# A change to a kernel

A Trainium2 kernel in raw Bass. Each change is traced through the code before it is run; then its result is given, and at the end why.

## The inputs

From the reference program:

~~~python
kernel_name = 'mk_adaln_d1_jaxref_r8_e93e4c'
_drawn_inputs = setup_inputs
def setup_inputs(seed: int=0):
    np.random.seed(seed)
    _w = jnp.asarray
    def _L0_attn_setup():
        import jax, jax.numpy as jnp
        import numpy as np
        B, T, D = (4, 512, 128)
        EPS = 1e-06
        key = jax.random.key(seed)
        ks = jax.random.split(key, 9)
        s = 0.02
        f32 = jnp.float32
        return {'x_seq': jax.random.normal(ks[0], (B, T, D), f32), 'W_q': jax.random.normal(ks[1], (D, D), f32) * s, 'b_q': jax.random.normal(ks[2], (D,), f32) * s, 'W_k': jax.random.normal(ks[3], (D, D), f32) * s, 'b_k': jax.random.normal(ks[4], (D,), f32) * s, 'W_v': jax.random.normal(ks[5], (D, D), f32) * s, 'b_v': jax.random.normal(ks[6], (D,), f32) * s, 'W_a': jax.random.normal(ks[7], (D, D), f32) * s, 'b_a': jax.random.normal(ks[8], (D,), f32) * s}
    _L0_attn_in = _L0_attn_setup()
    def _L0_ffn_setup():
        import jax, jax.numpy as jnp
        import numpy as np
        B, S, D, H, E, K = (4, 128, 128, 256, 8, 2)
        key = jax.random.key(seed)
        ks = jax.random.split(key, 5)
        s = 0.02
        return {'x': jax.random.normal(ks[0], (B, S, D), jnp.float32), 'W1': jax.random.normal(ks[1], (E, H, D), jnp.float32) * s, 'b1': jnp.zeros((E, H), jnp.float32), 'W2': jax.random.normal(ks[2], (E, D, H), jnp.float32) * s, 'b2': jnp.zeros((E, D), jnp.float32), 'Wg': jax.random.normal(ks[3], (E, D), jnp.float32) * s, 'bg': jnp.zeros((E,), jnp.float32)}
    _L0_ffn_in = _L0_ffn_setup()
    _L0_c = _w((lambda *s: np.random.randn(*s).astype(np.float32) * 0.05)(16, 128))
    _L0_wmod = _w((lambda *s: np.random.randn(*s).astype(np.float32) * 0.05)(128, 6 * 128) * 128 ** (-0.5))
    _d = {'L0_attn_x_seq': _L0_attn_in['x_seq'], 'L0_attn_W_q': _L0_attn_in['W_q'], 'L0_attn_b_q': _L0_attn_in['b_q'], 'L0_attn_W_k': _L0_attn_in['W_k'], 'L0_attn_b_k': _L0_attn_in['b_k'], 'L0_attn_W_v': _L0_attn_in['W_v'], 'L0_attn_b_v': _L0_attn_in['b_v'], 'L0_attn_W_a': _L0_attn_in['W_a'], 'L0_attn_b_a': _L0_attn_in['b_a'], 'L0_ffn_W1': _L0_ffn_in['W1'], 'L0_ffn_b1': _L0_ffn_in['b1'], 'L0_ffn_W2': _L0_ffn_in['W2'], 'L0_ffn_b2': _L0_ffn_in['b2'], 'L0_ffn_Wg': _L0_ffn_in['Wg'], 'L0_ffn_bg': _L0_ffn_in['bg'], 'L0_c': _L0_c, 'L0_wmod': _L0_wmod}
    _x0 = _d['L0_attn_x_seq']
    _d['L0_attn_x_seq'] = jax.random.normal(jax.random.fold_in(jax.random.key(seed), 1), (16, 256, 128), dtype=_x0.dtype)
    del _x0
    return _d
def setup_inputs(seed=0):
    import zlib
    import numpy as np
    out = dict(_drawn_inputs(seed))
    spreads = {'L0_ffn_b1': (0.0, 0.8), 'L0_ffn_b2': (0.0, 0.456), 'L0_ffn_bg': (0.0, 0.717)}
    factors = {'L0_attn_W_q': 8.0,
     'L0_attn_b_q': 48.165,
     'L0_attn_W_k': 8.0,
     'L0_attn_b_k': 60.669,
     'L0_attn_W_v': 6.253,
     'L0_attn_b_v': 8.0,
     'L0_attn_W_a': 8.0,
     'L0_attn_b_a': 8.0,
     'L0_ffn_W1': 7.168,
     'L0_ffn_W2': 5.469,
     'L0_ffn_Wg': 3.318}
    for name, (base, spread) in spreads.items():
        noise = np.random.default_rng([zlib.crc32(name.encode()), seed]).standard_normal(out[name].shape)
        drawn = base * np.exp(spread * noise) if base else spread * noise
        out[name] = jnp.asarray(drawn.astype(out[name].dtype))
    for name, factor in factors.items():
        out[name] = (out[name] * factor).astype(out[name].dtype)
    return out
~~~

## The kernel

This version passes the check below. Parts that the changes do not touch are left out, as marked.

~~~python
from contextlib import ExitStack
import concourse.bass as bass
from concourse import mybir
F32 = mybir.dt.float32
F32R = mybir.dt.float32r
ALU = mybir.AluOpType
ACT = mybir.ActivationFunctionType
AX = mybir.AxisListType
P = 128
B, S, D = 16, 256, 128
E, H = 8, 256
HB = H // P
T = B * S
TG = 4 * P
G = T // TG
J = TG // P
BG = TG // S
JB = S // P
VW = D + 4
SEQUENCES = [slice(b * S, (b + 1) * S) for b in range(BG)]
WARM_START, WARM_SPLIT, WARM_DECAY, WARM_MASK, WARM_NORM, WARM_H2, WARM_H2_LOW = 13, 6, 8, 8, 40, 8, 3
COLUMNS = B + 3 + E * HB + E
SC = S + P
LN_EPS = 1e-5
DEN_EPS = 1e-6
LOG_EPS = 1e-6
A_LEAST = -69.0
G_LEAST = 0.25
def adaln_block(nc, x, w_att, columns, rows, w1t, w2t, b2, wmod, out, gate_rows):
    ctx = ExitStack()
    with ctx:
        def sb(name, shape, dt=F32):
            return ctx.enter_context(nc.sbuf_tensor(name, shape, dt))
        def sem(name):
            return ctx.enter_context(nc.semaphore(name))
        x_all = sb("x_all", [P, G * J, D])
        gates = sb("gates", [P, B, 2, D])
        mod = sb("mod", [P, 4, B])
        watt = sb("watt", [P, 4, D])
        watt_hi = sb("watt_hi", [P, 3, D], F32R)
        watt_lo = sb("watt_lo", [P, 3, D], F32R)
        w1 = sb("w1", [P, E * H])
        w1_hi = sb("w1_hi", [P, E * H], F32R)
        w1_lo = sb("w1_lo", [P, E * H], F32R)
        w2 = sb("w2", [P, E, HB, D])
        column_data = sb("column_data", [P, COLUMNS])
        row_data = sb("row_data", [P, D + E])
        c_in, bqka, b1, wg = (column_data[:, i:j] for i, j in ((0, B), (B, B + 3), (B + 3, B + 3 + E * HB),
                                                                (B + 3 + E * HB, COLUMNS)))
        bv, bgate = row_data[:, 0:D], row_data[:, D:D + E]
        b2d = sb("b2d", [P, J, D])
        b2_halves = sb("b2_halves", [P, J, D], F32R)
        ident = sb("ident", [P, P])
        causal = sb("causal", [P, SC])
        before = sb("before", [P, E, E])
        half_power = sb("half_power", [P, J])
        carrier = sb("carrier", [P, 1])
        log_bias = sb("log_bias", [P, 1])
        c_exp = sb("c_exp", [P, B])
        c_den = sb("c_den", [P, B])
# ... lines 61 to 113 left out
        comb_halves = sb("comb_halves", [P, 2, J, 2, E])
        combT = sb("combT", [P, P], F32R)
        relu = sb("relu", [P, 2, HB, TG])
        acc = sb("acc", [P, J, D])
        scaled = sb("scaled", [P, J, D])
        def bank(name):
            return ctx.enter_context(nc.psum_tensor(name, [P, 512], F32))
        z_ps = [bank("z0"), bank("z1")]
        y_ps = [bank("y0"), bank("y1")]
        bank_a, bank_b, bank_c, bank_d = bank("bank_a"), bank("bank_b"), bank("bank_c"), bank("bank_d")
        def halves_of(ps):
            return [ps[:, b * S:(b + 1) * S] for b in range(BG)]
        FIRST_XN1 = [bank_a[:, 0:S], bank_c[:, 0:S]]
        FIRST_A = [bank_b[:, 0:S], y_ps[1][:, 0:S]]
        FIRST_XN2 = [bank_b[:, 0:S], bank_c[:, 0:S]]
        def needed(g, b, apart):
            return BG * g + (b + 1 if apart else BG)
        in_columns, in_rows, in_wmod_a, in_wmod_b, in_x0, in_watt, in_b2, in_w1, in_w2, in_rest = (
            sem(n) for n in ("in_columns", "in_rows", "in_wmod_a", "in_wmod_b", "in_x0", "in_watt", "in_b2", "in_w1", "in_w2", "in_rest"))
        ident_made, pool_step, pool_const, b2_zero, v_ones = (sem(n) for n in ("ident_made", "pool_step", "pool_const", "b2_zero", "v_ones"))
        c_exp_done, silu_done, mod_mm, gate_mm, mod_ready, g_taken, gate_step, g_ready, g_stored, g_loaded = (
            sem(n) for n in ("c_exp_done", "silu_done", "mod_mm", "gate_mm", "mod_ready", "g_taken", "gate_step", "g_ready",
                             "g_stored", "g_loaded"))
        g0_loaded = sem("g0_loaded")
        watt_split, w1_high, w1_split, once_step = sem("watt_split"), sem("w1_high"), sem("w1_split"), sem("once_step")
        var1, rstd1, xn1, xn1_T, h1_act, h1_split = (
            sem(n) for n in ("var1", "rstd1", "xn1", "xn1_T", "h1_act", "h1_split"))
        a_mm, k_mm, q_mm, v_mm = sem("a_mm"), sem("k_mm"), sem("q_mm"), sem("v_mm")
        a_clamped, a_exp_done, a_logs, log_g_done, decay_done = (
            sem(n) for n in ("a_clamped", "a_exp_done", "a_logs", "log_g_done", "decay_done"))
        k_done, q_done, v_done, wk_done = sem("k_done"), sem("q_done"), sem("v_done"), sem("wk_done")
        s_mm, s_masked, av_mm = sem("s_mm"), sem("s_masked"), sem("av_mm")
        var2, rstd2, xn2, xn2_T, h2_act, h2_split = (
            sem(n) for n in ("var2", "rstd2", "xn2", "xn2_T", "h2_act", "h2_split"))
        logits_mm, gap_done, gap_exp, comb_done, comb_T, combT_done, b2_mm = (
            sem(n) for n in ("logits_mm", "gap_done", "gap_exp", "comb_done", "comb_T", "combT_done", "b2_mm"))
        z_mm, relu_done, y_mm, acc_step, acc_free, result, stored = (
            sem(n) for n in ("z_mm", "relu_done", "y_mm", "acc_step", "acc_free", "result", "stored"))
        mod_taken, mod_late, v_gated, x2_kept, norm_step = (sem(n) for n in ("mod_taken", "mod_late", "v_gated", "x2_kept", "norm_step"))
        in_x1, halved, b2_split, last_rows, last_step = (
            sem(n) for n in ("in_x1", "halved", "b2_split", "last_rows", "last_step"))
        att_step, route_step, rank_done, comb1_done = (
            sem(n) for n in ("att_step", "route_step", "rank_done", "comb1_done"))
        B2_AFTER = 5
        ACC_STEPS = E * J + 1
        def acc_steps(e):
            return (e + 1) * J + (e > B2_AFTER)
        x_dram = x.rearrange("(n p) d -> p n d", p=P)
        out_dram = out.rearrange("(n p) d -> p n d", p=P)
        def split_w1_low(engine, i):
            cols = slice(i * E * H // 4, (i + 1) * E * H // 4)
            engine.tensor_tensor(w1_lo[:, cols], w1[:, cols], w1_hi[:, cols].bitcast(F32),
                                 ALU.subtract).then_inc(w1_split, 1)
        block = ctx.enter_context(nc.Block())
        @block.sync
        def _(sp):
            sp.dma_start(x_all[:, 0:J, :], x_dram[:, 0:J, :]).then_inc(in_x0, 16)
            sp.dma_start(watt[:].rearrange("p m n -> p (m n)"), w_att).then_inc(in_watt, 16)
            sp.dma_start(x_all[:, J:2 * J, :], x_dram[:, J:2 * J, :]).then_inc(in_x1, 16)
            sp.dma_start(w1[:], w1t).then_inc(in_w1, 16)
            sp.dma_start(w2[:].rearrange("p e h n -> p (e h n)"), w2t).then_inc(in_w2, 16)
            sp.wait_ge(b2_zero, 1)
            for j in range(J):
                for row in (2 * E * j, P // 2 + 2 * E * j):
                    sp.dma_start(b2d[row:row + 2 * E, j, :], b2).then_inc(in_b2, 16)
            sp.wait_ge(g_ready, 1)
            sp.dma_start(gate_rows, g_out[:]).then_inc(g_stored, 16)
            sp.wait_ge(g_stored, 16)
            for some, loaded in ((slice(0, BG), g0_loaded), (slice(BG, B), g_loaded)):
                sp.dma_start(gates[:, some].rearrange("p b m n -> p (b m n)"),
                             gate_rows[some, :].rearrange("b n -> (b n)").partition_broadcast(P)).then_inc(loaded, 16)
                if some.start == 0:
                    sp.dma_start(x_all[:, 2 * J:G * J, :], x_dram[:, 2 * J:G * J, :]).then_inc(in_rest, 16)
            with sp.Fori(0, G - 1) as g:
                sp.wait_ge(result, g + 1)
                sp.dma_start(out_dram[:, bass.ts(g, J), :], x_all[:, bass.ts(g, J), :]).then_inc(stored, 16)
            for b in range(BG):
                rows = slice((G - 1) * J + b * JB, (G - 1) * J + (b + 1) * JB)
                sp.wait_ge(last_rows, b + 1)
                sp.dma_start(out_dram[:, rows, :], x_all[:, rows, :]).then_inc(stored, 16)
            sp.wait_ge(stored, 16 * (G - 1 + BG))
        @block.gpsimd
        def _(pool):
            nc.gpsimd.memset(ident[:], 1.0).then_inc(pool_step, 1)
            pool.wait_ge(pool_step, 1)
            nc.gpsimd.affine_select(out=ident[:], in_=ident[:], compare_op=ALU.is_equal, fill=0.0, base=0,
                                    pattern=[[1, P]], channel_multiplier=-1).then_inc(ident_made, 1)
            nc.gpsimd.memset(causal[:], 1.0).then_inc(pool_step, 1)
            nc.gpsimd.memset(before[:], 1.0).then_inc(pool_step, 1)
            nc.gpsimd.memset(half_power[:], -0.5).then_inc(pool_const, 1)
            nc.gpsimd.memset(log_bias[:], 1.0 + LOG_EPS).then_inc(pool_const, 1)
            nc.gpsimd.memset(v[:], 1.0).then_inc(v_ones, 1)
            nc.gpsimd.memset(scaled[:], 0.0).then_inc(acc_free, 1)
            nc.gpsimd.memset(b2d[:], 0.0).then_inc(b2_zero, 1)
            pool.wait_ge(pool_step, 3)
            for first in (0, S):
                nc.gpsimd.affine_select(out=causal[:, first:first + P], in_=causal[:, first:first + P],
                                        compare_op=ALU.is_ge, fill=0.0, base=0,
                                        pattern=[[1, P]], channel_multiplier=-1).then_inc(pool_const, 1)
            nc.gpsimd.affine_select(out=before[:], in_=before[:], compare_op=ALU.is_gt, fill=0.0, base=0,
                                    pattern=[[1, E], [-1, E]], channel_multiplier=0).then_inc(pool_const, 1)
            def rstd_of(g, var, var_ready, parts, power, rstd_done):
                for i in range(parts):
                    tiles = slice(i * J // parts, (i + 1) * J // parts)
                    pool.wait_ge(var_ready, parts * g + i + 1)
                    nc.gpsimd.tensor_tensor(power[:, tiles], var[:, tiles], half_power[:, tiles],
                                            ALU.pow).then_inc(rstd_done, 1)
            def gate_of(g, which):
                return gates[:, bass.ts(g, BG), which, :].unsqueeze(2).to_broadcast([P, BG, JB, D])
            def gate_v(g):
                for b in range(BG):
                    pool.wait_ge(v_done, BG * g + b + 1)
                    rows = v[:, b * JB:(b + 1) * JB, 0:D]
                    nc.gpsimd.tensor_tensor(rows, rows, gates[:, g * BG + b, 0, :].unsqueeze(1).to_broadcast([P, JB, D]),
                                            ALU.mult).then_inc(v_gated, 1)
            def finish(g):
                pool.wait_ge(x2_kept, g + 1)
                pool.wait_ge(acc_step, ACC_STEPS * (g + 1))
                nc.gpsimd.tensor_tensor(scaled[:].rearrange("p (b j) d -> p b j d", b=BG),
                                        acc[:].rearrange("p (b j) d -> p b j d", b=BG), gate_of(g, 1),
                                        ALU.mult).then_inc(acc_free, 1)
                pool.wait_ge(acc_free, g + 2)
                nc.gpsimd.tensor_tensor(x_all[:, bass.ts(g, J), :], scaled[:], x_all[:, bass.ts(g, J), :],
                                        ALU.add).then_inc(result, 1)
                pool.wait_ge(result, g + 1)
            def experts(g, following, preparing):
                if following:
                    gate_v(g + 1)
                if preparing:
                    rstd_of(g + 2, var_in, var1, 1, rstd_in, rstd1)
                if following:
                    rstd_of(g + 1, var_eps, var2, BG, rstd, rstd2)
                if following:
                    finish(g)
            pool.wait_ge(pool_const, 5)
            rstd_of(0, var_in, var1, 1, rstd_in, rstd1)
            pool.wait_ge(g0_loaded, 16)
            gate_v(0)
            rstd_of(1, var_in, var1, 1, rstd_in, rstd1)
            pool.wait_ge(w1_high, 1)
            split_w1_low(nc.gpsimd, 1)
            split_w1_low(nc.gpsimd, 2)
            rstd_of(0, var_eps, var2, BG, rstd, rstd2)
            split_w1_low(nc.gpsimd, 3)
            pool.wait_ge(g_loaded, 16)
            with pool.Fori(0, G - 2) as g:
                experts(g, True, True)
            experts(G - 2, True, False)
        @block.scalar
        def _(act):
            act.dma_start(column_data[:], columns).then_inc(in_columns, 16)
            act.dma_start(wm[:, 0:2, :].rearrange("p m n -> p (m n)"), wmod[:, 0:2 * D]).then_inc(in_wmod_a, 16)
            act.dma_start(wm[:, 2:6, :].rearrange("p m n -> p (m n)"), wmod[:, 2 * D:6 * D]).then_inc(in_wmod_b, 16)
            nc.scalar.preload_act_table_set("natural_log_exp_and_others")
            act.dma_start(row_data[:], rows.partition_broadcast(P)).then_inc(in_rows, 16)
            act.wait_ge(in_columns, 16)
            nc.scalar.activation(c_exp[:], c_in, ACT.Exp, scale=-1.0).then_inc(c_exp_done, 1)
            def modulate(g, dst, ready, places, apart, shift, done):
                for b in range(BG):
                    act.wait_ge(ready, needed(g, b, apart))
                    nc.scalar.activation(dst[:, b * S:(b + 1) * S], places[b], ACT.Identity,
                                         scale=mod_now[:, shift + 1, b:b + 1],
                                         bias=mod_now[:, shift, b:b + 1]).then_inc(done, 1)
            def h1_of(g, places, apart=False):
                act.wait_ge(mod_taken, g + 1)
                modulate(g, h1, xn1_T, places, apart, 0, h1_act)
            def a_of(g):
                for b, cols in enumerate(SEQUENCES):
                    act.wait_ge(a_clamped, BG * g + b + 1)
                    nc.scalar.activation(a_exp[:, cols], a_in[:, cols], ACT.Exp, scale=-1.0).then_inc(a_exp_done, 1)
                for b, cols in enumerate(SEQUENCES):
                    act.wait_ge(a_exp_done, BG * g + b + 1)
                    nc.scalar.activation(a_up[:, cols], a_exp[:, cols], ACT.Ln, scale=LOG_EPS,
                                         bias=log_bias[:]).then_inc(a_logs, 1)
                    nc.scalar.activation(a_down[:, cols], a_exp[:, cols], ACT.Ln, scale=1.0, bias=1.0).then_inc(a_logs, 1)
            def k_of(g):
                act.wait_ge(k_mm, g + 1)
                nc.scalar.activation(kT[:], bank_c[:], ACT.Relu, bias=bqka[:, 1:2]).then_inc(k_done, 1)
            def q_of(g):
                act.wait_ge(q_mm, g + 1)
                nc.scalar.activation(qT[:], bank_d[:], ACT.Relu, bias=bqka[:, 0:1]).then_inc(q_done, 1)
            def decay_of(g):
                for b, cols in enumerate(SEQUENCES):
                    act.wait_ge(log_g_done, BG * g + b + 1)
                    nc.scalar.activation(decay[:, cols], log_g[:, cols], ACT.Exp).then_inc(decay_done, 1)
            def h2_of(g, places, apart=False):
                modulate(g, h2, xn2_T, places, apart, 2, h2_act)
                nc.scalar.copy(x_all[:, bass.ts(g, J), :], x2[:]).then_inc(x2_kept, 1)
            def gap_of(g):
                act.wait_ge(gap_done, g + 1)
                nc.scalar.activation(p_gap[:], gap[:], ACT.Exp).then_inc(gap_exp, 1)
            def relu_of(g, e):
                for hb in range(HB):
                    act.wait_ge(z_mm, HB * (E * g + e) + hb + 1)
                    nc.scalar.activation(relu[:, e % 2, hb, :], z_ps[hb][:], ACT.Relu,
                                         bias=b1[:, HB * e + hb:HB * e + hb + 1]).then_inc(relu_done, 1)
            def experts(g, following):
                for e in range(E):
                    relu_of(g, e)
                    if e == 0:
                        gap_of(g)
                        if following:
                            h1_of(g + 1, halves_of(bank_a))
                    if following and e == 2:
                        a_of(g + 1)
                        k_of(g + 1)
                    if following and e == 3:
                        q_of(g + 1)
                        decay_of(g + 1)
                    if following and e == E - 1:
                        h2_of(g + 1, halves_of(bank_b))
# ... lines 325 to 331 left out
            act.wait_ge(in_w1, 16)
            nc.scalar.copy(w1_hi[:], w1[:]).then_inc(w1_high, 1)
            act.wait_ge(mod_late, 1)
            h2_of(0, FIRST_XN2, True)
# ... lines 336 to 338 left out
        ATT_STEPS = 3 * J + 3 * BG
        NORM_STEPS = 2 * J
        ROUTE_STEPS = J + 9
        @block.vector
        def _(dve):
            once = [0]
            def after_once(instruction):
                once[0] += 1
                instruction.then_inc(once_step, 1)
                dve.wait_ge(once_step, once[0])
            att_count, route_count = [0], [0]
            def att_signal(instruction):
                att_count[0] += 1
                instruction.then_inc(att_step, 1)
            def att_wait(g):
                dve.wait_ge(att_step, ATT_STEPS * g + att_count[0])
            def att_hold(g):
                att_wait(g)
                nc.vector.memset(carrier[:], 0.0)
            def route_signal(instruction):
                route_count[0] += 1
                instruction.then_inc(route_step, 1)
            def route_wait(g):
                dve.wait_ge(route_step, ROUTE_STEPS * g + route_count[0])
            def normalise(g, rows, at, mean_var, power, rstd_ready, parts, dst, done):
                for j in range(J):
                    if j % (J // parts) == 0:
                        dve.wait_ge(rstd_ready, parts * g + j * parts // J + 1)
                    nc.vector.tensor_scalar(dst[:, j, :], rows[:, at + j, :], mean_var[:, j, 0:1], power[:, j:j + 1],
                                            ALU.subtract, ALU.mult).then_inc(done, 1)
            def measure_in(g):
                for j in range(J):
                    nc.vector.bn_stats(stats_in[:, j, :], x_all[:, g * J + j, :]).then_inc(norm_step, 1)
                dve.wait_ge(norm_step, NORM_STEPS * g + J)
                nc.vector.memset(carrier[:], 0.0)
                for j in range(J):
                    nc.vector.bn_aggr(mv_in[:, j, :], stats_in[:, j, :]).then_inc(norm_step, 1)
                dve.wait_ge(norm_step, NORM_STEPS * (g + 1))
                nc.vector.tensor_scalar_add(var_in[:], mv_in[:, :, 1], LN_EPS).then_inc(var1, 1)
            def normalise_in(g):
                normalise(g, x_all, g * J, mv_in, rstd_in, rstd1, 1, xn_in, xn1)
            def take_mod(g):
                nc.vector.tensor_copy(mod_now[:], mod[:, :, bass.ts(g, BG)]).then_inc(mod_taken, 1)
            def split_h1(g):
                att_count[0] = 0
                for b, cols in enumerate(SEQUENCES):
                    dve.wait_ge(h1_act, BG * g + b + 1)
                    att_signal(nc.vector.tensor_copy(h1_hi[:, cols], h1[:, cols]))
                    att_wait(g)
                    nc.vector.tensor_tensor(h1_lo[:, cols], h1[:, cols], h1_hi[:, cols].bitcast(F32),
                                            ALU.subtract).then_inc(h1_split, 1)
            def clamp_a(g, places, apart=False):
                for b, cols in enumerate(SEQUENCES):
                    dve.wait_ge(a_mm, needed(g, b, apart))
                    nc.vector.tensor_scalar(a_in[:, cols], places[b], bqka[:, 2:3], A_LEAST, ALU.add,
                                            ALU.max).then_inc(a_clamped, 1)
            def v_of(g):
                dve.wait_ge(v_mm, g + 1)
                for b in range(BG):
                    rows = slice(b * JB, (b + 1) * JB)
                    nc.vector.tensor_tensor(v[:, rows, 0:D], bank_a[:].rearrange("p (j d) -> p j d", j=J)[:, rows, :],
                                            bv.unsqueeze(1).to_broadcast([P, JB, D]), ALU.add).then_inc(v_done, 1)
            def sum_logs(g):
                for b in range(BG):
                    dve.wait_ge(a_logs, 2 * (BG * g + b + 1))
                    back = slice(b * S + S - 1, b * S - 1 if b else None, -1)
                    nc.vector.tensor_tensor_scan(log_g[:, back], a_up[:, back], a_down[:, back], 0.0,
                                                 ALU.add, ALU.subtract).then_inc(log_g_done, 1)
            def decay_k(g):
                dve.wait_ge(k_done, g + 1)
                for b, cols in enumerate(SEQUENCES):
                    dve.wait_ge(decay_done, BG * g + b + 1)
                    nc.vector.tensor_tensor(wkT[:, cols], kT[:, cols], decay[:, cols], ALU.mult).then_inc(wk_done, 1)
            def mask_scores(g):
                for b, ps in enumerate((bank_b, bank_c)):
                    dve.wait_ge(s_mm, BG * g + b + 1)
                    nc.vector.tensor_tensor(scores[:, b, :], ps[:, 0:SC], causal[:], ALU.mult).then_inc(s_masked, 1)
            def add_attention(g):
                if not isinstance(g, int) or g > 0:
                    dve.wait_ge(x2_kept, g)
                x2_step = []
                for b, ps in enumerate((bank_d, bank_a)):
                    tiles = slice(b * JB, (b + 1) * JB)
                    dve.wait_ge(av_mm, BG * g + b + 1)
                    att_signal(nc.vector.tensor_scalar_add(
                        den[:, tiles], ps[:].rearrange("p (j n) -> p j n", j=JB)[:, :, D], DEN_EPS))
                    att_wait(g)
                    att_signal(nc.vector.reciprocal(rden[:, tiles], den[:, tiles]))
                    att_wait(g)
                    for j in range(JB):
                        t = b * JB + j
                        att_signal(nc.vector.scalar_tensor_tensor(
                            out=x2[:, t, :], in0=ps[:, j * S:j * S + D], scalar=rden[:, t:t + 1],
                            in1=x_all[:, g * J + t, :], op0=ALU.mult, op1=ALU.add))
                        x2_step.append(att_count[0])
                for b in range(BG):
                    tiles = slice(b * JB, (b + 1) * JB)
                    for j in range(b * JB, (b + 1) * JB):
                        dve.wait_ge(att_step, ATT_STEPS * g + x2_step[j])
                        att_signal(nc.vector.bn_stats(stats[:, j, :], x2[:, j, :]))
                    att_hold(g)
                    for j in range(b * JB, (b + 1) * JB):
                        att_signal(nc.vector.bn_aggr(mv[:, j, :], stats[:, j, :]))
                    att_wait(g)
                    nc.vector.tensor_scalar_add(var_eps[:, tiles], mv[:, tiles, 1], LN_EPS).then_inc(var2, 1)
                assert att_count[0] == ATT_STEPS, att_count
            def normalise_x2(g):
                normalise(g, x2, 0, mv, rstd, rstd2, BG, xn, xn2)
            def split_h2(g):
                for b, cols in enumerate(SEQUENCES):
                    dve.wait_ge(h2_act, BG * g + b + 1)
                    nc.vector.tensor_copy(h2_hi[:, cols], h2[:, cols]).then_inc(h2_split, 1)
                    dve.wait_ge(h2_split, 2 * (BG * g + b) + 1)
                    nc.vector.tensor_tensor(h2_lo[:, cols], h2[:, cols], h2_hi[:, cols].bitcast(F32),
                                            ALU.subtract).then_inc(h2_split, 1)
            def route(g):
                route_count[0] = 0
# ... lines 456 to 464 left out
                route_wait(g)
                nc.vector.tensor_tensor(gap[:], top[:, :, 1], top[:, :, 0], ALU.subtract).then_inc(gap_done, 1)
                route_signal(nc.vector.tensor_tensor(
                    equal[:], equal[:], before[:].unsqueeze(1).to_broadcast([P, J, E, E]), ALU.mult))
# ... lines 469 to 491 left out
            def split_comb(g):
                nc.vector.tensor_copy(comb_hi[:], comb[:]).then_inc(halved, 1)
                dve.wait_ge(halved, 3 * g + 1)
                hi, whole = (c.unsqueeze(1).to_broadcast([P, 2, J, E]) for c in (comb_hi[:].bitcast(F32), comb[:]))
                nc.vector.tensor_copy(comb_halves[:, :, :, 0, :], hi).then_inc(halved, 1)
                nc.vector.tensor_tensor(comb_halves[:, :, :, 1, :], whole, hi, ALU.subtract).then_inc(halved, 1)
            def copy_combT(g):
                dve.wait_ge(comb_T, g + 1)
                nc.vector.tensor_copy(combT[:], bank_c[:, 0:P]).then_inc(combT_done, 1)
# ... lines 501 to 518 left out
            def add_b2(g):
                dve.wait_ge(b2_mm, g + 1)
                dve.wait_ge(acc_step, ACC_STEPS * g + acc_steps(B2_AFTER))
                nc.vector.tensor_tensor(acc[:].rearrange("p j d -> p (j d)"), bank_c[:],
                                        acc[:].rearrange("p j d -> p (j d)"), ALU.add).then_inc(acc_step, 1)
            def experts(g, following, preparing):
                if following:
                    take_mod(g + 1)
                route(g)
                if following:
                    split_h1(g + 1)
                add_expert(g, 0)
                if following:
                    clamp_a(g + 1, halves_of(bank_b))
                add_expert(g, 1)
                if following:
                    v_of(g + 1)
                if preparing:
                    measure_in(g + 2)
                if following:
                    sum_logs(g + 1)
                if preparing:
                    normalise_in(g + 2)
                if following:
                    decay_k(g + 1)
                add_expert(g, 2)
                dve.wait_ge(comb_done, g + 1)
                split_comb(g)
                if following:
                    mask_scores(g + 1)
                add_expert(g, 3)
                if following:
                    add_attention(g + 1)
                add_expert(g, 4)
                if following:
                    normalise_x2(g + 1)
                copy_combT(g)
                add_expert(g, 5)
                add_b2(g)
                if following:
                    split_h2(g + 1)
                add_expert(g, 6)
                add_expert(g, 7)
            def finish_last():
# ... lines 563 to 566 left out
                for b in range(BG):
                    rows = slice(b * JB, (b + 1) * JB)
                    both = slice(g * J + b * JB, g * J + (b + 1) * JB)
                    dve.wait_ge(acc_step, ACC_STEPS * g + acc_steps(E - 1) - J + (b + 1) * JB)
                    nc.vector.tensor_tensor(scaled[:, rows, :], acc[:, rows, :],
                                            gates[:, g * BG + b, 1, :].unsqueeze(1).to_broadcast([P, JB, D]),
                                            ALU.mult).then_inc(last_step, 1)
                    dve.wait_ge(last_step, b + 1)
                    nc.vector.tensor_tensor(x_all[:, both, :], scaled[:, rows, :], x_all[:, both, :],
                                            ALU.add).then_inc(last_rows, 1)
            def take_modulation(i):
                dve.wait_ge(mod_mm, i + 1)
                mod_ps = z_ps[0][:, 2 * i * B:2 * (i + 1) * B].rearrange("p (m b) -> p m b", m=2)
                nc.vector.tensor_copy(mod[:, 2 * i, :], mod_ps[:, 0, :]).then_inc(mod_ready, 1)
                nc.vector.tensor_scalar_add(mod[:, 2 * i + 1, :], mod_ps[:, 1, :], 1.0).then_inc(mod_ready, 1)
                dve.wait_ge(mod_ready, 2 * (i + 1))
            dve.wait_ge(in_x0, 16)
            measure_in(0)
            dve.wait_ge(c_exp_done, 1)
            after_once(nc.vector.tensor_scalar_add(c_den[:], c_exp[:], 1.0))
            after_once(nc.vector.reciprocal(c_rec[:], c_den[:]))
            nc.vector.tensor_tensor(c_silu[:], c_in, c_rec[:], ALU.mult).then_inc(silu_done, 1)
            normalise_in(0)
            take_modulation(0)
            nc.vector.tensor_copy(mod_now[:, 0:2, :], mod[:, 0:2, 0:BG]).then_inc(mod_taken, 1)
            dve.wait_ge(in_watt, 16)
            after_once(nc.vector.tensor_copy(watt_hi[:], watt[:, 0:3, :]))
            nc.vector.tensor_tensor(watt_lo[:], watt[:, 0:3, :], watt_hi[:].bitcast(F32),
                                    ALU.subtract).then_inc(watt_split, 1)
            split_h1(0)
            dve.wait_ge(g_taken, 2)
            nc.vector.tensor_scalar(g_sign[:], g_raw[:], 0.0, 2.0, ALU.is_ge, ALU.mult).then_inc(gate_step, 1)
            nc.vector.tensor_scalar_max(g_mag[:], g_abs[:], G_LEAST).then_inc(gate_step, 1)
            dve.wait_ge(gate_step, 2)
            nc.vector.scalar_tensor_tensor(out=g_out[:], in0=g_sign[:], scalar=-1.0, in1=g_mag[:],
                                           op0=ALU.add, op1=ALU.mult).then_inc(g_ready, 1)
            clamp_a(0, FIRST_A, True)
            take_modulation(1)
            nc.vector.tensor_copy(mod_now[:, 2:4, :], mod[:, 2:4, 0:BG]).then_inc(mod_late, 1)
            dve.wait_ge(k_mm, 1)
            nc.vector.tensor_scalar(kT[:], bank_c[:], bqka[:, 1:2], 0.0, ALU.add, ALU.max).then_inc(k_done, 1)
            dve.wait_ge(q_mm, 1)
            nc.vector.tensor_scalar(qT[:], bank_d[:], bqka[:, 0:1], 0.0, ALU.add, ALU.max).then_inc(q_done, 1)
            sum_logs(0)
            decay_k(0)
            dve.wait_ge(in_rows, 16)
            dve.wait_ge(v_ones, 1)
            v_of(0)
            dve.wait_ge(pool_const, 5)
            mask_scores(0)
            dve.wait_ge(in_x1, 16)
            measure_in(1)
            add_attention(0)
            normalise_x2(0)
            dve.wait_ge(w1_high, 1)
            split_w1_low(nc.vector, 0)
            normalise_in(1)
            split_h2(0)
            dve.wait_ge(in_b2, 16 * 2 * J)
            after_once(nc.vector.tensor_copy(b2_halves[:], b2d[:]))
            nc.vector.tensor_tensor(b2_halves[P // 2:], b2d[P // 2:], b2_halves[P // 2:].bitcast(F32),
                                    ALU.subtract).then_inc(b2_split, 1)
            dve.wait_ge(in_rest, 16)
            with dve.Fori(0, G - 2) as g:
                experts(g, True, True)
            experts(G - 2, True, False)
            experts(G - 1, False, False)
            finish_last()
        @block.tensor
        def _(pe):
            def mm(dst, lhsT, rhs, start=True, stop=True):
                return nc.tensor.matmul(dst, lhsT, rhs, start=start, stop=stop)
            def in_halves(dst, w_hi, w_lo, m_hi, m_lo):
                mm(dst, w_hi, m_hi, stop=False)
                mm(dst, w_hi, m_lo, start=False, stop=False)
                return mm(dst, w_lo, m_hi, start=False)
            def transpose_rows(g, rows, ready, places, done):
                for b in range(BG):
                    pe.wait_ge(ready, J * g + (b + 1) * JB)
                    for j in range(JB):
                        last = nc.tensor.transpose(places[b][:, j * P:(j + 1) * P], rows[:, b * JB + j, :], ident[:])
                    last.then_inc(done, 1)
            def a_and_k(g, places):
                for b in range(BG):
                    cols = slice(b * S, (b + 1) * S)
                    pe.wait_ge(h1_split, BG * g + b + 1)
                    in_halves(places[b], watt_hi[:, 2, :], watt_lo[:, 2, :], h1_hi[:, cols], h1_lo[:, cols]).then_inc(a_mm, 1)
                in_halves(bank_c[:], watt_hi[:, 1, :], watt_lo[:, 1, :], h1_hi[:], h1_lo[:]).then_inc(k_mm, 1)
            def v_of(g):
                for j in range(J):
                    last = mm(bank_a[:, j * D:(j + 1) * D], h1[:, j * P:(j + 1) * P], watt[:, 3, :])
                last.then_inc(v_mm, 1)
            def q_of(g):
                in_halves(bank_d[:], watt_hi[:, 0, :], watt_lo[:, 0, :], h1_hi[:], h1_lo[:]).then_inc(q_mm, 1)
            def scores_of(g):
                pe.wait_ge(q_done, g + 1)
                for b, ps in enumerate((bank_b, bank_c)):
                    t0 = b * S
                    pe.wait_ge(wk_done, BG * g + b + 1)
                    mm(ps[:, 0:S], wkT[:, t0:t0 + P], qT[:, t0:t0 + S])
                    mm(ps[:, S:SC], wkT[:, t0 + P:t0 + S], qT[:, t0 + P:t0 + S]).then_inc(s_mm, 1)
            def values_of(g):
                for b, ps in enumerate((bank_d, bank_a)):
                    pe.wait_ge(v_gated, BG * g + b + 1)
                    pe.wait_ge(s_masked, BG * g + b + 1)
                    mm(ps[:, 0:D + 1], scores[:, b, 0:P], v[:, b * JB, 0:D + 1])
                    mm(ps[:, S:S + D + 1], scores[:, b, P:S], v[:, b * JB, 0:D + 1], stop=False)
                    mm(ps[:, S:S + D + 1], scores[:, b, S:SC], v[:, b * JB + 1, 0:D + 1],
                       start=False).then_inc(av_mm, 1)
            def logits_of(g):
                pe.wait_ge(h2_act, BG * (g + 1))
                if not isinstance(g, int) or g > 0:
                    pe.wait_ge(acc_step, ACC_STEPS * (g - 1) + acc_steps(B2_AFTER) + 1)
                for j in range(J):
                    last = mm(bank_c[:, j * E:(j + 1) * E], h2[:, j * P:(j + 1) * P], wg)
                last.then_inc(logits_mm, 1)
            def transpose_comb(g):
                pe.wait_ge(halved, 3 * (g + 1))
                nc.tensor.transpose(bank_c[:, 0:P], comb_halves[:].rearrange("p r j h e -> p (r j h e)"),
                                    ident[:]).then_inc(comb_T, 1)
            def b2_of(g):
                pe.wait_ge(combT_done, g + 1)
                pe.wait_ge(b2_split, 1)
                mm(bank_c[:], combT[:], b2_halves[:].rearrange("k j d -> k (j d)")).then_inc(b2_mm, 1)
            def hidden(g, e):
                for hb in range(HB):
                    if e > 0:
                        pe.wait_ge(relu_done, HB * (E * g + e - 1) + hb + 1)
                    w = slice((HB * e + hb) * P, (HB * e + hb + 1) * P)
                    in_halves(z_ps[hb][:], w1_hi[:, w], w1_lo[:, w], h2_hi[:], h2_lo[:]).then_inc(z_mm, 1)
            def expert_out(g, e):
                pe.wait_ge(relu_done, HB * (E * g + e) + HB)
                if e >= 2:
                    pe.wait_ge(acc_step, ACC_STEPS * g + acc_steps(e - 2))
                else:
                    pe.wait_ge(gap_done, g + 1)
                for j in range(J):
                    for hb in range(HB):
                        last = mm(y_ps[e % 2][:, j * D:(j + 1) * D], relu[:, e % 2, hb, j * P:(j + 1) * P],
                                  w2[:, e, hb, :], start=hb == 0, stop=hb == HB - 1)
                last.then_inc(y_mm, 1)
            def experts(g, following):
                hidden(g, 0)
                if following:
                    transpose_rows(g + 1, xn_in, xn1, halves_of(bank_a), xn1_T)
                hidden(g, 1)
                expert_out(g, 0)
                hidden(g, 2)
                if following:
                    a_and_k(g + 1, halves_of(bank_b))
                expert_out(g, 1)
                hidden(g, 3)
                if following:
                    v_of(g + 1)
                    q_of(g + 1)
                expert_out(g, 2)
                hidden(g, 4)
                expert_out(g, 3)
                if following:
                    scores_of(g + 1)
                hidden(g, 5)
                if following:
                    values_of(g + 1)
                expert_out(g, 4)
                hidden(g, 6)
                transpose_comb(g)
                expert_out(g, 5)
                hidden(g, 7)
                b2_of(g)
                if following:
                    transpose_rows(g + 1, xn, xn2, halves_of(bank_b), xn2_T)
                expert_out(g, 6)
                expert_out(g, 7)
                if following:
                    logits_of(g + 1)
                    pe.wait_ge(h2_split, 2 * BG * (g + 2))
            def keep_warm(count):
                for _ in range(count):
                    nc.tensor.transpose(z_ps[1][:, 0:P], ident[:], ident[:])
            pe.wait_ge(ident_made, 1)
            keep_warm(WARM_START)
            def modulation(places, chunks):
                for place, chunk in zip(places, chunks):
                    last = mm(z_ps[0][:, place * B:(place + 1) * B], wm[:, chunk, :], c_silu[:])
                last.then_inc(mod_mm, 1)
            pe.wait_ge(in_wmod_a, 16)
            pe.wait_ge(silu_done, 1)
            modulation((0, 1), (0, 1))
            transpose_rows(0, xn_in, xn1, FIRST_XN1, xn1_T)
            pe.wait_ge(in_wmod_b, 16)
            pe.wait_ge(mod_ready, 2)
            modulation((2, 3), (3, 4))
            for i, chunk in enumerate((2, 5)):
                last = mm(y_ps[0][0:B, i * D:(i + 1) * D], c_silu[:], wm[:, chunk, :])
            last.then_inc(gate_mm, 1)
            keep_warm(WARM_SPLIT)
            pe.wait_ge(watt_split, 1)
            a_and_k(0, FIRST_A)
            q_of(0)
            v_of(0)
            keep_warm(WARM_DECAY)
            scores_of(0)
            keep_warm(WARM_MASK)
            values_of(0)
            keep_warm(WARM_NORM)
            transpose_rows(0, xn, xn2, FIRST_XN2, xn2_T)
            keep_warm(WARM_H2)
            pe.wait_ge(in_columns, 16)
            logits_of(0)
            keep_warm(WARM_H2_LOW)
            pe.wait_ge(h2_split, 2 * BG)
            pe.wait_ge(w1_split, 4)
            pe.wait_ge(in_w2, 16)
            with pe.Fori(0, G - 1) as g:
                experts(g, True)
            experts(G - 1, False)
def kernel(**inputs):
    import numpy as np
    import concourse.bacc as bacc
    from concourse.bass_utils import run_bass_kernel_spmd
    def a(name):
        return np.asarray(inputs["L0_" + name])
    arrays = {
        "x": a("attn_x_seq").reshape(T, D),
        "w_att": np.concatenate([a(f"attn_W_{m}").T for m in "qkav"], axis=1),
        "columns": np.concatenate([a("c").T, np.stack([a(f"attn_b_{m}") for m in "qka"], axis=1),
                                   a("ffn_b1").reshape(E * HB, P).T, a("ffn_Wg").T], axis=1),
        "rows": np.concatenate([a("attn_b_v"), a("ffn_bg")]),
        "w1t": a("ffn_W1").transpose(2, 0, 1).reshape(D, E * H),
        "w2t": a("ffn_W2").reshape(E, D, HB, P).transpose(3, 0, 2, 1).reshape(P, E * HB * D),
        "b2": np.concatenate([a("ffn_b2")] * 2),
        "wmod": a("wmod"),
    }
    arrays = {name: np.ascontiguousarray(value) for name, value in arrays.items()}
    nc = bacc.Bacc("TRN2", target_bir_lowering=False, num_devices=1)
    args = {name: nc.dram_tensor(f"{name}_dram", value.shape, F32, kind="ExternalInput").ap()
            for name, value in arrays.items()}
    out = nc.dram_tensor("out_dram", (T, D), F32, kind="ExternalOutput").ap()
    gate_rows = nc.dram_tensor("gate_rows", (B, 2 * D), F32, kind="Internal").ap()
    adaln_block(nc, out=out, gate_rows=gate_rows, **args)
    got = run_bass_kernel_spmd(nc, [{f"{name}_dram": value for name, value in arrays.items()}], core_ids=[0])
    return got.results[0]["out_dram"].reshape(B, S, D)
~~~

## The check

Each version is built for the chip and then run in the instruction-level simulator with its race detector on. The run must end, and the outputs must be finite and agree with the reference within bounds. A version can fail by a data race, a semaphore race, a deadlock, NaN or inf, wrong values, a read of memory that it has not written, or a refusal by the build. The simulator fills memory that was never written with NaN and refuses most reads of bytes that still belong to an earlier tile.

## Change 1, to the kernel above

~~~diff
--- before.py
+++ after.py
@@ -18,7 +18,7 @@
 JB = S // P
 VW = D + 4
 SEQUENCES = [slice(b * S, (b + 1) * S) for b in range(BG)]
-WARM_START, WARM_SPLIT, WARM_DECAY, WARM_MASK, WARM_NORM, WARM_H2, WARM_H2_LOW = 13, 6, 8, 8, 40, 8, 3
+WARM_START, WARM_SPLIT, WARM_DECAY, WARM_MASK, WARM_NORM, WARM_H2, WARM_H2_LOW = 13, 4, 8, 8, 40, 8, 3
 COLUMNS = B + 3 + E * HB + E
 SC = S + P
 LN_EPS = 1e-5
@@ -150,8 +150,8 @@
         z_mm, relu_done, y_mm, acc_step, acc_free, result, stored = (
             sem(n) for n in ("z_mm", "relu_done", "y_mm", "acc_step", "acc_free", "result", "stored"))
         mod_taken, mod_late, v_gated, x2_kept, norm_step = (sem(n) for n in ("mod_taken", "mod_late", "v_gated", "x2_kept", "norm_step"))
-        in_x1, halved, b2_split, last_rows, last_step = (
-            sem(n) for n in ("in_x1", "halved", "b2_split", "last_rows", "last_step"))
+        in_x1, halved, b2_high, b2_split, last_rows, last_step = (
+            sem(n) for n in ("in_x1", "halved", "b2_high", "b2_split", "last_rows", "last_step"))
         att_step, route_step, rank_done, comb1_done = (
             sem(n) for n in ("att_step", "route_step", "rank_done", "comb1_done"))
         B2_AFTER = 5
@@ -160,10 +160,6 @@
             return (e + 1) * J + (e > B2_AFTER)
         x_dram = x.rearrange("(n p) d -> p n d", p=P)
         out_dram = out.rearrange("(n p) d -> p n d", p=P)
-        def split_w1_low(engine, i):
-            cols = slice(i * E * H // 4, (i + 1) * E * H // 4)
-            engine.tensor_tensor(w1_lo[:, cols], w1[:, cols], w1_hi[:, cols].bitcast(F32),
-                                 ALU.subtract).then_inc(w1_split, 1)
         block = ctx.enter_context(nc.Block())
         @block.sync
         def _(sp):
@@ -245,16 +241,27 @@
                     rstd_of(g + 1, var_eps, var2, BG, rstd, rstd2)
                 if following:
                     finish(g)
+            def low_of_w1(i):
+                cols = slice(i * E * H // 4, (i + 1) * E * H // 4)
+                nc.gpsimd.tensor_tensor(w1_lo[:, cols], w1[:, cols], w1_hi[:, cols].bitcast(F32),
+                                        ALU.subtract).then_inc(w1_split, 1)
             pool.wait_ge(pool_const, 5)
             rstd_of(0, var_in, var1, 1, rstd_in, rstd1)
             pool.wait_ge(g0_loaded, 16)
             gate_v(0)
+            pool.wait_ge(w1_high, 1)
+            low_of_w1(0)
             rstd_of(1, var_in, var1, 1, rstd_in, rstd1)
-            pool.wait_ge(w1_high, 1)
-            split_w1_low(nc.gpsimd, 1)
-            split_w1_low(nc.gpsimd, 2)
+            low_of_w1(1)
             rstd_of(0, var_eps, var2, BG, rstd, rstd2)
-            split_w1_low(nc.gpsimd, 3)
+            low_of_w1(2)
+            low_of_w1(3)
+            pool.wait_ge(in_b2, 16 * 2 * J)
+            nc.gpsimd.tensor_copy(b2_halves[:], b2d[:]).then_inc(b2_high, 1)
+            pool.wait_ge(b2_high, 1)
+            nc.gpsimd.tensor_tensor(b2_halves[P // 2:], b2d[P // 2:], b2_halves[P // 2:].bitcast(F32),
+                                    ALU.subtract).then_inc(b2_split, 1)
+            pool.wait_ge(b2_split, 1)
             pool.wait_ge(g_loaded, 16)
             with pool.Fori(0, G - 2) as g:
                 experts(g, True, True)
@@ -263,8 +270,8 @@
         def _(act):
             act.dma_start(column_data[:], columns).then_inc(in_columns, 16)
             act.dma_start(wm[:, 0:2, :].rearrange("p m n -> p (m n)"), wmod[:, 0:2 * D]).then_inc(in_wmod_a, 16)
+            nc.scalar.preload_act_table_set("natural_log_exp_and_others")
             act.dma_start(wm[:, 2:6, :].rearrange("p m n -> p (m n)"), wmod[:, 2 * D:6 * D]).then_inc(in_wmod_b, 16)
-            nc.scalar.preload_act_table_set("natural_log_exp_and_others")
             act.dma_start(row_data[:], rows.partition_broadcast(P)).then_inc(in_rows, 16)
             act.wait_ge(in_columns, 16)
             nc.scalar.activation(c_exp[:], c_in, ACT.Exp, scale=-1.0).then_inc(c_exp_done, 1)
@@ -618,14 +625,8 @@
             measure_in(1)
             add_attention(0)
             normalise_x2(0)
-            dve.wait_ge(w1_high, 1)
-            split_w1_low(nc.vector, 0)
+            split_h2(0)
             normalise_in(1)
-            split_h2(0)
-            dve.wait_ge(in_b2, 16 * 2 * J)
-            after_once(nc.vector.tensor_copy(b2_halves[:], b2d[:]))
-            nc.vector.tensor_tensor(b2_halves[P // 2:], b2d[P // 2:], b2_halves[P // 2:].bitcast(F32),
-                                    ALU.subtract).then_inc(b2_split, 1)
             dve.wait_ge(in_rest, 16)
             with dve.Fori(0, G - 2) as g:
                 experts(g, True, True)
@@ -689,6 +690,8 @@
                 pe.wait_ge(b2_split, 1)
                 mm(bank_c[:], combT[:], b2_halves[:].rearrange("k j d -> k (j d)")).then_inc(b2_mm, 1)
             def hidden(g, e):
+                if e % 2 == 0:
+                    pe.wait_ge(w1_split, e // 2 + 1)
                 for hb in range(HB):
                     if e > 0:
                         pe.wait_ge(relu_done, HB * (E * g + e - 1) + hb + 1)
@@ -775,7 +778,6 @@
             logits_of(0)
             keep_warm(WARM_H2_LOW)
             pe.wait_ge(h2_split, 2 * BG)
-            pe.wait_ge(w1_split, 4)
             pe.wait_ge(in_w2, 16)
             with pe.Fori(0, G - 1) as g:
                 experts(g, True)
~~~

### Trace

1. The hunks, in order.
   - `WARM_SPLIT` goes from 6 to 4: two fewer warm-up transposes into `z_ps[1]`.
   - A semaphore `b2_high` is added to a name tuple.
   - The shared `split_w1_low` is removed.
   - Pool: `low_of_w1(0..3)` is spread between the `rstd_of` calls. It touches `w1`, `w1_hi`, `w1_lo` and `w1_split`. The b2 split moves here, touching `b2d`, `b2_halves`, `in_b2`, `b2_high` and `b2_split`.
   - Scalar: the table preload moves ahead of the second `wm` DMA.
   - Vector: quarter 0 of the w1 split, its `w1_high` wait, the `in_b2` wait and the b2 split go. `split_h2(0)` now precedes `normalise_in(1)`.
   - Tensor: `hidden` waits on `w1_split` for even `e`. The wait for 4 before the loop goes.

2. `WARM_SPLIT`: `keep_warm` writes `z_ps[1][:, 0:P]` from `ident`. Do any waits count these transposes? They carry no `then_inc`. `hidden` later starts its own group in `z_ps[1]` with `start=True`, so the data left there is irrelevant. The hunk changes timing only.

3. Names. The tuple has six targets and six strings, in the same order. `low_of_w1` is defined before its first call. Are there callers of `split_w1_low` in parts left out? The old wait for 4 is met by exactly four printed calls (vector 0; pool 1, 2, 3), each adding 1, and all four are replaced. A fifth call would have been an extra increment, and the printed ones already account for the count.

4. Quarter size against the new PE waits. E*H = 2048, so quarter i is columns 512i to 512i+511. `hidden(g, e)` reads `w = slice((HB*e+hb)*P, ...)`, which is columns 256e to 256e+255.
   - e=0 and e=1 lie in quarter 0, with `w1_split >= 1`.
   - e=2 and e=3 lie in quarter 1, with `>= 2`.
   - e=4 and e=5 lie in quarter 2, with `>= 3`.
   - e=6 and e=7 lie in quarter 3, with `>= 4`.

   Odd e has no wait of its own but follows the even one on the PE queue. In a middle trip g=3 and in the last, g=7, the semaphore stands at 4 and every wait passes.

5. Can `w1_split >= 1` be met by another quarter? All increments now come from Pool, in order 0, 1, 2, 3. The Trainium skill says consecutive Pool instructions are no barrier between Q7 cores, but each core takes its share of N before N+1, and an instruction completes only when all eight cores are done. So completion of N+1 implies completion of N, and value 1 means quarter 0. Previously two engines incremented this semaphore and only the total showed quarter 0; here the single producer, in order 0, 1, 2, 3, is what makes the partial waits sound.

6. Source of `w1_hi` for PE. ACT does `act.wait_ge(in_w1, 16)`, then the copy with `w1_high`. Pool waits `w1_high >= 1` before `low_of_w1(0)`, and PE waits on Pool. The chain covers all of `w1_hi`, and it covers `w1` for Pool. Closed by `pool.wait_ge(w1_high, 1)`.

7. Does Pool's earlier `w1_high` wait close a cycle? Pool now stops there before `rstd_of(1)`.
   - ACT reaches `w1_high` after the first group's work (lines 325 to 331 are left out) and before `h2_of(0)`.
   - The consumer of `rstd1 >= 2` is `normalise_in(1)` on vector, now after `split_h2(0)`. Nothing in ACT's first-group work needs `xn1` of group 1.
   - `gate_v(0)`, which `values_of(0)` needs, is still before the wait.
   - `rstd_of(0, var_eps...)` already stood behind the `w1_high` wait, so ACT's unseen lines cannot depend on `rstd2`: the old order would have hung.

   No cycle arises here.

8. Pool afterwards. `rstd_of(1)` needs `var1 >= 2`, from `measure_in(1)`, which vector issues before `add_attention(0)` without needing `w1_high`. Then `low_of_w1(1)`. Then `rstd_of(0, var_eps)` needs `var2 >= 1` and `>= 2`, from `add_attention(0)`, which needs `av_mm`, `v_gated` and `s_masked`, all available. Then quarters 2 and 3. PE's `hidden(0, 2)` waits for 2 and `hidden(0, 6)` for 4; Pool does not wait on anything from the loop before these. The order is acyclic.

9. Vector's exchange. `split_h2(0)` waits `h2_act >= 1`, then `>= 2`. Those need `xn2_T`, from PE's `transpose_rows(0, xn, xn2, ...)`, which waits `xn2` from `normalise_x2(0)`, issued earlier. Its `h2_split` waits are 1 and 3, each met by its own preceding copy: increments run 1, 2, 3, 4. PE's `h2_split >= 4` follows. `normalise_in(1)` gives `xn1` 5 to 8; PE needs 6 and 8 in `transpose_rows(1)`, after `hidden(0,0)`. `hidden(0,0)` does not hold vector back, since vector meets no loop wait before `normalise_in(1)`.

10. Does `normalise_in(1)` overwrite `xn_in` too soon? PE read it for group 0 before `xn1_T`, which ACT and then vector's `h1_act` waits in `split_h1(0)` passed long ago. Moving the write later only adds distance. `mod_now` is rewritten by `take_mod(1)`; ACT's last reader is `h2_of(0)`, and the `h2_act >= 2` wait in `split_h2(0)` still comes before it.

11. The b2 split on Pool. The memset of `b2d` signals `b2_zero`; sync then issues 2*J = 8 DMAs of 16 each, so 128, exactly `16 * 2 * J`, a total no smaller set reaches. Copy to `b2_halves`, `b2_high`, wait 1, subtract in place on partitions 64 to 127, `b2_split`. All operands are SBUF, so Pool may take them, and all three start at partition 64. Pool already wrote F32R in `w1_lo`, and a copy F32 to F32R is an ordinary conversion. `in_b2` depends only on sync's queue, where the waits before it are `b2_zero`, already raised. PE's `b2_split >= 1` stands in `b2_of`, before its matmul. Does anything else printed read `b2_halves`? Outside the split itself, only that matmul does.

12. Values. Partitions 0 to 63 keep the high part, and 64 to 127 become `b2d - high`. That is the former arithmetic, and the low part takes up any difference in rounding.

13. Waits that went with the removed vector block: `w1_high`, `in_b2` and one `once_step`. Vector has no printed reader of `w1_hi` or `b2d` left. `w1_high` precedes `h2_act` on ACT's FIFO queue anyway. `once[0]` is a build-time counter, so remaining waits keep matching. For later vector statistics, `measure_in(2)` has its own `norm_step` waits. `add_expert` and most of `route` are partly left out; the printed entry to the loop, `take_mod`, reads `mod`, already waited through `mod_ready`.

14. PE's removed wait for 4. Did it also protect a bank? `hidden(0,0)` writes `z_ps[0]`, last read by vector in `take_modulation(1)`, earlier on the queue than `split_h2(0)`, which PE awaits via `h2_split >= 4`. `bank_a` for `transpose_rows(1)` was last read in `add_attention(0)`, covered by the same wait.

15. ACT preload. It moves between two DMA starts and is still before the first `activation`. `in_wmod_b` keeps its count.

16. Weighing. No fault was found. The riskiest new access is PE reading `w1_lo` quarter by quarter while Pool still writes later quarters; `pe.wait_ge(w1_split, e // 2 + 1)` closes it, with Pool as sole producer. The residual doubt is Pool's F32R copy and the unseen lines. The forecast is that the version passes.

Verdict before the run: it passes the check (chance of passing: 90 in 100).

### Result

The version passed the check.

## Why change 1 passed

A near version failed with a data race:

~~~text
RaceCondition: Serialization hazard (Pool instruction with Q7 core 0 reading SBUF partitions 64-79 then Pool instruction with Q7 core 4 reading SBUF partitions 64-79): the earlier instruction is Pool instruction #29 and engine Pool is only synchronized with Pool instructions through #28 when the current instruction issues; two Q7 cores both reading, or both writing, the same 16 SBUF partitions at the same time can corrupt data and hang the Pool engine (seen on trn2 hardware). Make the Pool engine wait for the earlier instruction's completion before it issues the current one.
Earlier instruction:
[cut]
~~~

From that version to this one:

~~~diff
--- before.py
+++ after.py
@@ -262,4 +262,5 @@
             nc.gpsimd.tensor_tensor(b2_halves[P // 2:], b2d[P // 2:], b2_halves[P // 2:].bitcast(F32),
                                     ALU.subtract).then_inc(b2_split, 1)
+            pool.wait_ge(b2_split, 1)
             pool.wait_ge(g_loaded, 16)
             with pool.Fori(0, G - 2) as g:
~~~

The easiest place to break was the b2 split moved to Pool. Its last instruction, `nc.gpsimd.tensor_tensor(b2_halves[P // 2:], b2d[P // 2:], ...)`, starts at partition 64. By the rule the message applies, the Q7 cores are counted from the operand's start partition, so core 0 serves partitions 64-79 there; in a Pool instruction starting at partition 0, core 4 serves them. If both run at once, two cores read the same 16 partitions.

The next Pool compute instruction is in the loop: `experts` begins with `gate_v(g + 1)`, whose operands start at partition 0. Neither `pool.wait_ge(g_loaded, 16)` nor the `v_done` wait shows that the subtract has finished. The near version, without `pool.wait_ge(b2_split, 1)`, was refused with "Q7 core 0 reading SBUF partitions 64-79 then ... Q7 core 4". The message as printed does not name the lines; the earlier one is this subtract, the only Pool compute instruction printed that starts at partition 64 and the one the added wait covers, and the later one is likely that first multiply.

The added wait holds Pool until the subtract completes. On the other side, `pool.wait_ge(b2_high, 1)` orders the partition-0 copy before the subtract. In the kernel before the change this subtract ran on vector, so Pool had no such pair. The rule comes from the message; the Trainium skill's GPSIMD page gives core k partitions 16k to 16k+15 and says that consecutive Pool instructions do not synchronise the cores, but it does not state this hazard.

On a chip. No chip run of this version is shown, and a pass in the simulator leaves that open.

The trace in hindsight. The forecast was right, but the deciding hazard was missed. Step 11 came closest: it noted "all three start at partition 64" and listed "`b2_split`" without asking why Pool itself then waits on it.

Step 16 is false in "The riskiest new access is PE reading `w1_lo` quarter by quarter": the riskiest was the partition-64 subtract beside partition-0 Pool work, closed by `pool.wait_ge(b2_split, 1)`.

Step 5's core-by-core argument holds for the four quarters, which all start at partition 0. Steps 3, 4 and 9 recount correctly. Step 7 leaned on left-out lines 325 to 331. The pass settles the doubt over Pool's F32R copy for this check.

To carry over. When work on a partition slice that does not start at 0 moves to Pool, check that a wait on completion separates it from the Pool instructions before and after it that start at another partition, even where they share no data.
